# A change to a kernel

A Trainium2 kernel in raw Bass for eight cores. Each change is traced through the code before it is run; then its result is given, and at the end why.

## The inputs

From the reference program:

~~~python
kernel_name = 'mk_prb_d1_jaxref_2048_acd927'
def setup_inputs(seed: int = 0):
    np.random.seed(seed)
    _w = jnp.asarray
    def _L0_attn_setup():
        import jax, jax.numpy as jnp
        import numpy as np
        B, T, C = (2, 2048, 2048)
        H, KVH = (8, 2)
        DH = C // H
        ROPE_BASE = 10000.0
        NEG = -1000000000.0
        def _rope_tables(t, d):
            inv = 1.0 / ROPE_BASE ** (jnp.arange(0, d, 2, dtype=jnp.float32) / d)
            f = jnp.arange(t, dtype=jnp.float32)[:, None] * inv[None, :]
            cos = jnp.concatenate([jnp.cos(f), jnp.cos(f)], axis=-1)
            sin = jnp.concatenate([jnp.sin(f), jnp.sin(f)], axis=-1)
            return (cos, sin)
        def _apply_rope(x, cos, sin):
            d = x.shape[-1] // 2
            x1, x2 = (x[..., :d], x[..., d:])
            rot = jnp.concatenate([-x2, x1], axis=-1)
            return x * cos + rot * sin
        def _head_dirs():
            trig = np.array([[sx, sy, sz] for sx in (1.0, -1.0) for sy in (1.0, -1.0) for sz in (1.0, -1.0)], dtype=np.float32)
            return jnp.asarray(trig / np.sqrt(3.0))
        key = jax.random.key(seed)
        ks = jax.random.split(key, 6)
        s = 0.02
        return {'x': jax.random.normal(ks[0], (B, T, C), jnp.float32), 'Wq': jax.random.normal(ks[1], (C, H * DH), jnp.float32) * s, 'Wk': jax.random.normal(ks[2], (C, KVH * DH), jnp.float32) * s, 'Wv': jax.random.normal(ks[3], (C, KVH * DH), jnp.float32) * s, 'Wo': jax.random.normal(ks[4], (C, C), jnp.float32) * s, 'head_scales': jax.random.normal(ks[5], (H,), jnp.float32) * 0.1}
    _L0_attn_in = _L0_attn_setup()
    def _L0_ffn_setup():
        import jax, jax.numpy as jnp
        import numpy as np
        EPS = 1e-08
        def ternary_quantize(w):
            threshold = 0.7 * jnp.mean(jnp.abs(w), axis=-1, keepdims=True)
            q = jnp.where(w > threshold, 1.0, jnp.where(w < -threshold, -1.0, 0.0)).astype(w.dtype)
            return w + jax.lax.stop_gradient(q - w)
        key = jax.random.key(seed)
        k1, k2, k3 = jax.random.split(key, 3)
        B, S, D_in, D_out = (4, 2048, 2048, 2048)
        x = jax.random.normal(k1, (B, S, D_in), dtype=jnp.float32)
        bound = np.sqrt(6.0 / D_in)
        weight = jax.random.uniform(k2, (D_out, D_in), dtype=jnp.float32, minval=-bound, maxval=bound)
        bias = jax.random.normal(k3, (D_out,), dtype=jnp.float32) * 0.01
        return {'x': x, 'weight': weight, 'bias': bias}
    _L0_ffn_in = _L0_ffn_setup()
    _d = {
        "L0_attn_x": _L0_attn_in["x"],
        "L0_attn_Wq": _L0_attn_in["Wq"],
        "L0_attn_Wk": _L0_attn_in["Wk"],
        "L0_attn_Wv": _L0_attn_in["Wv"],
        "L0_attn_Wo": _L0_attn_in["Wo"],
        "L0_attn_head_scales": _L0_attn_in["head_scales"],
        "L0_ffn_weight": _L0_ffn_in["weight"],
        "L0_ffn_bias": _L0_ffn_in["bias"],
    }
    _x0 = _d["L0_attn_x"]
    _d["L0_attn_x"] = jax.random.normal(jax.random.fold_in(jax.random.key(seed), 1), (8, 2048, 2048), dtype=_x0.dtype)
    del _x0
    return _d
~~~

## The kernel

This version passes the check below. Parts that the changes do not touch are left out, as marked.

~~~python
import numpy as np
import ml_dtypes
import concourse.bass as bass
import concourse.mybir as mybir
from contextlib import ExitStack
from concourse.bass_utils import run_bass_kernel_spmd
F32 = mybir.dt.float32
BF16 = mybir.dt.bfloat16
AF = mybir.ActivationFunctionType
ALU = mybir.AluOpType
AX = mybir.AxisListType
bfd = ml_dtypes.bfloat16
B, T, C = 8, 2048, 2048
H, KVH, DH = 8, 2, 256
NT = T // 128
NCH = C // 128
NEG = -1.0e9
# ... lines 18 to 31 stand in the diff
    tb = trig.astype(bfd).astype(np.float32)
    dirs = np.zeros((128, 24), dtype=np.float32)
# ... lines 34 to 43 left out
_CONSTS = host_constants()
_CACHED = {}
def unit(u):
    h, qt = u // NT, u % NT
    return h, qt, qt // 4, qt % 4
def s_banks(u):
    _, qt, g, j = unit(u)
# ... lines 51 to 57 left out
JOBS = []
A_BANKS = 6
def _job(key, who):
    JOBS.append((key, who))
# ... lines 62 to 69 left out
for _tb in range(3):
    for _half in range(2):
        _job(("Q", 0, _tb, _half), "a")
# ... lines 73 to 115 stand in the diff
        _job(("OV", _h, _g, 0), "a")
        _job(("OV", _h, _g, 1), "a")
# ... lines 118 to 121 left out
JOB = {key: n for n, (key, _) in enumerate(JOBS)}
BANK = [n % A_BANKS if n < N_A else 4 + n % 4 for n in range(len(JOBS))]
# ... lines 124 to 129 left out
F_LIST = [key for key, _ in JOBS if key[0] == "F"]
F_NO = {key: k for k, key in enumerate(F_LIST)}
QP_NO = {key: k for k, key in enumerate(key for key, _ in JOBS if key[0] == "QP")}
# ... lines 133 to 140 stand in the diff
for _key, _who in TURNS:
    _c[_who] += 1
    TURNED.append((_who, _c[_who]))
ROPES = [("k", tb, kv) for tb in range(4) for kv in range(2)] + [("q", 0, tb) for tb in range(3)]
# ... lines 145 to 151 stand in the diff
        return JOB[("K", key[1], 2 * key[2])], JOB[("K", key[1], 2 * key[2] + 1)]
    return JOB[("Q", key[1], key[2], 0)], JOB[("Q", key[1], key[2], 1)]
def build_program():
    nc = bass.Bass("TRN2", target_bir_lowering=False)
    ap = {}
    def inp(name, shape, dt):
        ap[name] = nc.dram_tensor(name, shape, dt, kind="ExternalInput").ap()
# ... lines 159 to 162 left out
    inp("WV", [C, KVH * DH], F32)
    inp("WO", [C, C], F32)
# ... lines 165 to 178 stand in the diff
    with ExitStack() as ctx:
# ... lines 180 to 184 left out
        def new(name, cols, dt):
            size = cols * (4 if dt == F32 else 2)
            place[name] = top[0]
            top[0] += (size + 31) // 32 * 32
            assert top[0] <= nc.sbuf_usable_end, name
            return nc.alloc_sbuf_tensor_at(name, [128, cols], dt, offset=place[name])
        def over(name, cols, dt, where, shift=0):
            return nc.alloc_sbuf_tensor_at(name, [128, cols], dt, offset=place[where] + shift)
# ... lines 193 to 196 left out
        def sem(name):
            return ec(nc.semaphore(name))
# ... lines 199 to 209 stand in the diff
        eg = [new(f"eg{k}", T, BF16) for k in range(2)]
        pt = new("pt", NCH * 512, BF16)
        ptb = new("ptb", 12 * 512, BF16)
# ... lines 213 to 220 stand in the diff
        maskG = new("maskG_sb", 128, F32)
        hs = new("hs_sb", H, F32)
        hs2 = new("hs2", 2 * H, F32)
# ... lines 224 to 230 stand in the diff
        tqb = new("tqb", 4, F32)
        cm = new("cm", 2 * NT * H, F32)
        sums = [new(f"sums{k}", 8, F32) for k in range(2)]
# ... lines 234 to 254 stand in the diff
        def jbank(b):
            return ps_s[:, b * 512:(b + 1) * 512] if b < 4 else (ps_j + ps_t)[b - 4][:, :]
        def tbank(n):
            return ps_t[n % 2][:, :].bitcast(BF16)
        d_const = sem("d_const")
# ... lines 260 to 271 stand in the diff
        d_ao = [sem(f"d_ao{k}") for k in range(2)]
        d_aoT = [sem(f"d_aoT{k}") for k in range(H)]
        d_wo = [sem(f"d_wo{k}") for k in range(4)]
        d_yb = [sem(f"d_yb{k}") for k in range(NYB)]
        d_out = [sem(f"d_out{k}") for k in range(NYB)]
        p_turn = sem("p_turn")
        p_job = sem("p_job")
        p_s = sem("p_s")
        p_o = sem("p_o")
        a_turn = sem("a_turn")
        a_job = sem("a_job")
        a_sqrt = sem("a_sqrt")
        a_norm = sem("a_norm")
        a_abs = sem("a_abs")
# ... lines 286 to 288 left out
        v_job = sem("v_job")
        v_hs = sem("v_hs")
        v_st = sem("v_st")
        v_rp = sem("v_rp")
        v_cm = sem("v_cm")
        v_q = sem("v_q")
# ... lines 295 to 302 left out
        def copied(e, n):
            who, value = COPIED[n]
            e.wait_ge(a_job if who == "a" else v_job, value)
        def turned(e, n):
            who, value = TURNED[n]
            e.wait_ge(a_turn if who == "a" else v_turn, value)
# ... lines 309 to 321 stand in the diff
                    sp.wait_ge(d_y[k % 3], 16 * (k // 3))
# ... lines 323 to 357 stand in the diff
                if j == 0 and u >= 8:
                    _, _, g2, _ = unit(u - 8)
                    sp.wait_ge(p_job, JOB[("OV", unit(u - 8)[0], g2, 1)] + 1)
# ... lines 361 to 372 stand in the diff
                    else:
                        sp.wait_ge(v_cm, 2)
# ... lines 375 to 394 stand in the diff
                sp.wait_ge(d_pt[k], 16 * (NU // 4))
            for n in range(64):
                o, tb = n // 4, n % 4
                if n >= NYB:
                    sp.wait_ge(d_out[n % NYB], 16 * (n // NYB))
# ... lines 400 to 405 left out
        def _(gp):
# ... lines 407 to 410 left out
            for q in range(4):
                gp.dma_start(out=wk[:, q * 2048:(q + 1) * 2048].rearrange("p (c n) -> p c n", c=4),
                             in_=ap["WK"][q * 512:(q + 1) * 512, :].rearrange("(c p) n -> p c n", p=128)
# ... lines 414 to 439 stand in the diff
                if s >= 6 and (s - 6) % 4 == 0 and s - 3 < NU:
                    h, _, g, _ = unit(s - 3)
                    for half in range(2):
# ... lines 443 to 464 stand in the diff
                gp.dma_start(out=ap["OUTT"][o * 128:(o + 1) * 128, tb * 512:(tb + 1) * 512],
                             in_=yb[n % NYB][:]).then_inc(d_out[n % NYB], 16)
        @block.tensor
        def _(pe):
# ... lines 469 to 474 left out
            def turn(key, src, lo, cnt):
                n = TURN[key]
                if n >= 2:
                    turned(pe, n - 2)
                bank = tbank(n)
                for b in range(cnt):
                    m = pe.transpose(bank[:, b * 128:(b + 1) * 128],
                                     src[:, lo + b * 128:lo + (b + 1) * 128], ident[:])
                m.then_inc(p_turn, 1)
# ... lines 484 to 494 left out
            def by_block(key, weight, c0, c1, ready):
                n = JOB[key]
                tb = key[2] if key[0] != "K" else key[1]
                if c0 == 0:
                    ready()
                    open_job(n)
                o = jbank(BANK[n])
                for c in range(c0, c1):
                    x = (tb * NCH + c) * 512
                    m = pe.matmul(o, weight(c), xnT[:, x:x + 512], start=c == 0, stop=c == NCH - 1)
                if c1 == NCH:
                    m.then_inc(p_job, 1)
            def k_job(tb, mth):
                by_block(("K", tb, mth), lambda c: wk[:, c * 512 + mth * 128:c * 512 + mth * 128 + 128],
# ... lines 509 to 525 stand in the diff
                pe.wait_ge(v_rp, 4 * ROPE[("q", h, tb)] + 4)
                o = open_job(n)
                for j in range(4):
# ... lines 529 to 535 stand in the diff
                    for half in range(2):
# ... lines 537 to 541 left out
                            k_job(tt // 4 - 1, mth)
# ... lines 543 to 551 stand in the diff
            pe.wait_ge(v_cm, 2)
            o = open_job(JOB[("CM",)])
            for i, src in enumerate((cmx, cmn)):
                for qt in range(NT):
                    lo = (i * NT + qt) * H
                    m = pe.matmul(o[:, lo:lo + H], src[0:H, qt * 128:(qt + 1) * 128], ident[0:H, 0:H],
                                  start=True, stop=True)
# ... lines 559 to 571 stand in the diff
                if u == 0:
# ... lines 573 to 576 left out
                if j == 0:
                    pe.wait_ge(v_rp, 4 * ROPE[("q", h, g)] + 4)
                b0 = s_banks(u)[0] * 512
                q0 = qT[:, qt * 128:(qt + 1) * 128]
                q1 = qT[:, T + qt * 128:T + (qt + 1) * 128]
# ... lines 582 to 588 stand in the diff
                pe.matmul(ps_s[:, lo:lo + 128], ident[:], maskS[:], start=False, stop=True).then_inc(p_s, 1)
            def weigh(h, g, half):
# ... lines 591 to 594 left out
                o = open_job(n)
# ... lines 596 to 602 stand in the diff
            for s in range(NSLOT):
# ... lines 604 to 615 left out
            def obank(n):
                k = n % 8
# ... lines 618 to 624 stand in the diff
                    m.then_inc(p_o, 1)
            pe.wait_ge(a_es, NU)
# ... lines 627 to 634 left out
            for o in range(2, NT):
# ... lines 636 to 642 left out
                else:
                    for tb in range(4):
                        pe.wait_ge(v_o, 4 * (o - 2) + tb + 1)
                        for c in range(NCH):
# ... lines 647 to 653 stand in the diff
            def turn_x(tt):
                n = TURN[("x", tt, 1)]
                ve.wait_ge(p_turn, n + 1)
                dst = xnT[:].rearrange("p (tb c t) -> p tb c t", tb=4, c=NCH)
                lo = (tt % 4) * 128
                ve.tensor_copy(dst[:, tt // 4, 8:16, lo:lo + 128],
                               tbank(n).rearrange("p (c t) -> p c t", c=8)).then_inc(v_turn, 1)
            def rope(key):
                r = ROPE[key]
# ... lines 663 to 672 stand in the diff
                copied(ve, nA)
                copied(ve, nB)
                if key[0] == "q" and key[1] >= 1:
# ... lines 676 to 692 stand in the diff
                    v0 = 5 * tt
                    ve.wait_ge(d_xt[tt % 3], 16 * (tt // 3 + 1))
                    if tt >= 2:
                        ve.wait_ge(a_norm, tt - 1)
# ... lines 697 to 712 left out
                    v_copy(tt - 2)
# ... lines 714 to 731 stand in the diff
                k = QP_NO[key]
                o = jbank(BANK[n])
                cols = slice(h * NT + 4 * tb, h * NT + 4 * tb + 4)
                cmv = cm[:].rearrange("p (i q h) -> p i q h", i=2, h=H)
                ve.wait_ge(p_job, n + 1)
                if k >= 1:
                    ve.wait_ge(v_qp, 3 * k)
                ve.tensor_copy(qp[:, cols], o[:, 0:4]).then_inc(v_qp, 1)
                ve.scalar_tensor_tensor(tqa[:], o[:, 0:4], -1.0, cmv[:, 0, 4 * tb:4 * tb + 4, h],
                                        ALU.mult, ALU.mult).then_inc(v_qp, 1)
                ve.scalar_tensor_tensor(tqb[:], o[:, 0:4], -1.0, cmv[:, 1, 4 * tb:4 * tb + 4, h],
                                        ALU.mult, ALU.mult).then_inc(v_job, 1)
                copied(ve, n)
                ve.tensor_tensor(nmg[:, cols], tqa[:], tqb[:], ALU.min).then_inc(v_qp, 1)
            def f_copy(key):
                _, o, tb = key
                n = JOB[key]
                k = F_NO[key]
                ve.wait_ge(d_x[k % 3], 16 * (k // 3 + 1))
                ve.wait_ge(p_job, n + 1)
                ve.scalar_tensor_tensor(xy[k % 3][:], jbank(BANK[n]), bias[:, o:o + 1], xy[k % 3][:],
                                        ALU.add, ALU.add).then_inc(v_job, 1)
            copied(ve, JOB[("KP", 3)])
            ve.tensor_tensor_scan(cmx[0:H, :], kprow[0:H, :], kprow[0:H, :], -3.0e38, ALU.max, ALU.max
                                  ).then_inc(v_cm, 1)
# ... lines 757 to 763 stand in the diff
            ve.wait_ge(p_job, n + 1)
            ve.tensor_copy(cm[:], jbank(BANK[n])[:, 0:2 * NT * H]).then_inc(v_job, 1)
# ... lines 766 to 777 stand in the diff
                    ve.wait_ge(d_kpb[h % 2], 16 * (h // 2 + 1))
                if j == 0:
                    ve.wait_ge(v_qp, 3 * QP_NO[("QP", h, g)] + 3)
                if u >= 2:
                    ve.wait_ge(a_eg, u - 1)
                ve.scalar_tensor_tensor(gd[u % 2][:], kpb[h % 2][:, qt * 128:(qt + 1) * 128],
                                        qp[:, u:u + 1], maskG[:], ALU.mult, ALU.add).then_inc(v_gd, 1)
            diagonal(0)
# ... lines 786 to 791 stand in the diff
                    sm, e, g_ = sums[u % 2], es[u % 3], eg[u % 2]
# ... lines 793 to 808 left out
                if join:
# ... lines 810 to 819 stand in the diff
                    ve.tensor_scalar(e[:, 0:kl], e[:, 0:kl], sm[:, 6:7], None, ALU.mult).then_inc(v_sc, 1)
                    ve.wait_ge(v_sc, 2 * u + 2)
# ... lines 822 to 827 stand in the diff
# ... lines 828 to 831 left out
        def _(ac):
# ... lines 833 to 863 left out
            for tb in range(4):
                n = JOB[("KP", tb)]
# ... lines 866 to 901 stand in the diff
                ac.wait_ge(p_job, n + 1)
# ... lines 903 to 912 stand in the diff
                    kl = (qt + 1) * 128
                    if s >= 2:
                        ac.wait_ge(v_pc, s - 1)
                    ac.wait_ge(v_gd, s + 1)
# ... lines 917 to 926 left out
                if s < NU:
# ... lines 928 to 931 left out
                    ac.activation(es[s % 3][:, 0:kl], ps_s[:, b0:b0 + kl], AF.Exp, bias=nmx[s % 2][:],
                                  accum_out=sm[:, 0:1]).then_inc(a_es, 1)
                if s >= 6 and (s - 6) % 4 == 0 and s - 3 < NU:
# ... lines 935 to 940 stand in the diff
    x = np.ascontiguousarray(np.asarray(L0_attn_x, dtype=np.float32))
    wq = np.ascontiguousarray(np.asarray(L0_attn_Wq, dtype=np.float32))
    wk = np.ascontiguousarray(np.asarray(L0_attn_Wk, dtype=np.float32))
    wv = np.ascontiguousarray(np.asarray(L0_attn_Wv, dtype=np.float32))
    wo = np.ascontiguousarray(np.asarray(L0_attn_Wo, dtype=np.float32))
    hs = np.asarray(L0_attn_head_scales, dtype=np.float32)
    wf = np.ascontiguousarray(np.asarray(L0_ffn_weight, dtype=np.float32))
    bias = np.ascontiguousarray(np.asarray(L0_ffn_bias, dtype=np.float32).reshape(NCH, 128).T)
# ... lines 949 to 955 stand in the diff
# ... lines 956 to 970 left out
~~~

## The check

Each version is built for the chip and then run in the instruction-level simulator with its race detector on. The run must end, and the outputs must be finite and agree with the reference within bounds. A version can fail by a data race, a semaphore race, a deadlock, NaN or inf, wrong values, a read of memory that it has not written, or a refusal by the build. The simulator fills memory that was never written with NaN and refuses most reads of bytes that still belong to an earlier tile.

## Change 1, to the kernel above

~~~diff
--- before.py
+++ after.py
@@ -18,14 +18,13 @@
 SCALE = 1.0 / 16.0
 NU = H * NT
 NSLOT = NU + 3
-EARLY = 4
 def host_constants():
     d = {}
     inv = 1.0 / (10000.0 ** (np.arange(0, DH, 2, dtype=np.float64) / DH))
     t = np.arange(T, dtype=np.float64)
     f = t[:, None] * inv[None, :]
-    d["cosT"] = np.cos(f).T.astype(bfd).copy()
-    d["sinT"] = np.sin(f).T.astype(bfd).copy()
+    cs = np.stack([np.cos(f).T.astype(bfd), np.sin(f).T.astype(bfd)], axis=1)
+    d["CS"] = np.ascontiguousarray(cs.reshape(128, 2, 4, 512).transpose(2, 0, 1, 3).reshape(4, 128, 1024))
     d["ident"] = np.eye(128, dtype=bfd)
     trig = np.array([[sx, sy, sz] for sx in (1.0, -1.0) for sy in (1.0, -1.0)
                      for sz in (1.0, -1.0)], dtype=np.float64) / np.sqrt(3.0)
@@ -73,43 +72,55 @@
 _job(("CM",), "v")
 for _tb in range(3):
     _job(("QP", 0, _tb), "v")
-for _k in range(4 * EARLY):
-    _job(("F", _k // 4, _k % 4), "v")
 N_A = len(JOBS)
 def main_job(s):
     if s >= NU:
         return None
     h, qt, g, j = unit(s)
-    if j < 2 and (g == 0 or h < H - 1):
-        return ("Q", h, 3, j) if g == 0 else ("Q", h + 1, g - 1, j)
-    if h < H - 1:
-        if g >= 1 and j >= 2:
-            k = 6 * h + 2 * (g - 1) + j - 2
-            return ("F", EARLY + k // 4, k % 4)
-    elif 4 <= qt <= 9:
-        k = 6 * h + qt - 4
-        return ("F", EARLY + k // 4, k % 4)
-    return None
-def end_job(s):
-    if s >= NU:
-        return None
-    h, qt, g, j = unit(s)
-    if j == 3:
-        if g == 0:
-            return ("QP", h, 3)
-        if h < H - 1:
-            return ("QP", h + 1, g - 1)
-    return None
+    if qt < 2:
+        return ("Q", h, 3, qt)
+    if h == H - 1:
+        k = qt - 2 if qt < 6 else qt - 3 if 7 <= qt < 11 else None
+    elif g == 0:
+        k = j - 2
+    elif j < 2:
+        k = 2 * g + j
+    else:
+        return ("Q", h + 1, g - 1, j - 2)
+    return None if k is None else ("F", 2 * h + k // 4, k % 4)
 def rope_at(s):
     if s >= NU:
         return None
     h, qt, g, j = unit(s)
-    if j == 2:
-        if g == 0:
-            return (h, 3)
-        if h < H - 1:
-            return (h + 1, g - 1)
+    if qt == 2:
+        return (h, 3)
+    if j == 0 and g >= 2 and h < H - 1:
+        return (h + 1, g - 2)
+    if qt == 0 and h >= 1:
+        return (h, 2)
     return None
+def end_job(s):
+    pair = rope_at(s - 1) if s >= 1 else None
+    return ("QP",) + pair if pair else None
+def tern_step(s):
+    if s >= NU:
+        return None
+    h, qt, _, _ = unit(s)
+    if 1 <= qt <= 5:
+        return 2 * h + 1, qt - 2
+    if 8 <= qt <= 12 and h < H - 1:
+        return 2 * h + 2, qt - 9
+    return None
+def tern_load(s):
+    if s >= NU or unit(s)[0] == H - 1:
+        return None
+    h, qt, _, _ = unit(s)
+    return 2 * h + 2 if qt == 6 else 2 * h + 3 if qt == 13 else None
+def tern_turn(s):
+    if s >= NU:
+        return None
+    h, qt, _, _ = unit(s)
+    return 2 * h + 1 if qt == 6 else 2 * h + 2 if qt == 14 and h < H - 1 else None
 for _s in range(NSLOT):
     if _s >= 6 and (_s - 6) % 4 == 0 and _s - 3 < NU:
         _h, _, _g, _ = unit(_s - 3)
@@ -133,8 +144,6 @@
 TURNS = []
 for _tt in range(NT):
     TURNS += [(("x", _tt, 0), "a"), (("x", _tt, 1), "v")]
-for _o in range(NT):
-    TURNS += [(("w", _o, 0), "a"), (("w", _o, 1), "a")]
 TURN = {key: n for n, (key, _) in enumerate(TURNS)}
 _c = {"a": 0, "v": 0}
 TURNED = []
@@ -145,7 +154,10 @@
 for _s in range(NU):
     if rope_at(_s):
         ROPES.append(("q",) + rope_at(_s))
-R_A = len([key for key in ROPES if key[0] == "k" or key[1:] in ((0, 0), (0, 1), (0, 2))])
+R_A = 11
+CS_LAST = [2 * tb + 1 for tb in range(4)] + list(range(8, len(ROPES)))
+CS_TB = [tb for tb in range(4)] + [key[2] for key in ROPES[8:]]
+CS_OF = [r // 2 if r < 8 else r - 4 for r in range(len(ROPES))]
 ROPE = {key: r for r, key in enumerate(ROPES)}
 def pair_jobs(key):
     if key[0] == "k":
@@ -165,14 +177,12 @@
     inp("WF", [C, C], F32)
     inp("BIAS", [128, NCH], F32)
     inp("HS", [128, H], F32)
-    inp("cosT", [128, T], BF16)
-    inp("sinT", [128, T], BF16)
+    inp("CS", [4, 128, 1024], BF16)
     inp("ident", [128, 128], BF16)
     inp("dirs", [128, 24], BF16)
     inp("maskS", [128, 128], BF16)
     inp("maskG", [128, 128], F32)
     ap["OUTT"] = nc.dram_tensor("OUTT", [C, T], F32, kind="ExternalOutput").ap()
-    qf_dram = nc.dram_tensor("qf_dram", [NT, 128, C], BF16, kind="Internal").ap()
     kp_dram = nc.dram_tensor("kp_dram", [H, T], BF16, kind="Internal").ap()
     ao_dram = nc.dram_tensor("ao_dram", [2 * H, 128, T], BF16, kind="Internal").ap()
     y_dram = nc.dram_tensor("y_dram", [C, T], F32, kind="Internal").ap()
@@ -199,11 +209,11 @@
         xnT = new("xnT", 4 * NCH * 512, BF16)
         kT = new("kT", 4 * T, BF16)
         vt = new("vt", NT * 512, BF16)
-        wq = [new(f"wq{k}", NCH * 256, BF16) for k in range(2)]
+        wq = new("wq", NCH * 256, BF16)
+        wf = new("wf", C, F32)
         qT = new("qT", 2 * T, BF16)
-        qf = [new(f"qf{k}", C, BF16) for k in range(2)]
-        cosT = new("cosT_sb", T, BF16)
-        sinT = new("sinT_sb", T, BF16)
+        qf = new("qf", C, BF16)
+        cs = [new(f"cs{k}", 1024, BF16) for k in range(2)]
         raw0 = new("raw0", 1024, BF16)
         kpb = [new(f"kpb{k}", T, BF16) for k in range(2)]
         es = [new(f"es{k}", T, BF16) for k in range(3)]
@@ -213,8 +223,8 @@
         xy = [new(f"xy{k}", 512, F32) for k in range(3)]
         ao = [new(f"ao{k}", 512, BF16) for k in range(2)]
         gd = [new(f"gd{k}", 128, F32) for k in range(2)]
-        qst0 = over("qst0", C, BF16, "ptb")
-        raw = [raw0, over("raw1", 1024, BF16, "ptb", 4096)]
+        tern = new("tern", C, BF16)
+        ltn = new("ltn", 1024, BF16)
         ident = new("ident_sb", 128, BF16)
         dirs = new("dirs_sb", 24, BF16)
         maskS = new("maskS_sb", 128, BF16)
@@ -224,7 +234,7 @@
         bias = new("bias_sb", NCH, F32)
         bst = [new(f"bst{k}", 24, F32) for k in range(2)]
         st = [new(f"st{k}", 8, F32) for k in range(2)]
-        thr = [new(f"thr{k}", 2, F32) for k in range(2)]
+        thr = new("thr", 2, F32)
         qp = new("qp", H * NT, F32)
         nmg = new("nmg", H * NT, F32)
         tqa = new("tqa", 4, F32)
@@ -234,21 +244,21 @@
         nmx = [new(f"nmx{k}", 1, F32) for k in range(2)]
         wv = over("wv", NCH * 512, BF16, "pt")
         wk = over("wk", NCH * 512, BF16, "es0")
-        xt = [over("xt0", C, F32, "qT"), over("xt1", C, F32, "qf0"), over("xt2", C, F32, "kpb0")]
+        xt = [over("xt0", C, F32, "qT"), over("xt1", C, F32, "ptb"), over("xt2", C, F32, "kpb0")]
         xn = [over("xn0", C, BF16, "eg1"), over("xn1", C, BF16, "xy0")]
-        wf = [over("wf0", C, F32, "es0"), over("wf1", C, F32, "pt")]
-        ltn = over("ltn", C, BF16, "pt", 8192)
-        tern = [over("tern0", C, BF16, "es2"), over("tern1", C, BF16, "pt", 12288)]
-        qfa = [qf[0], qf[1], over("qfa2", C, BF16, "wq1"), over("qfa3", C, BF16, "wq1", 4096)]
-        qst = [qst0, over("qst1", C, BF16, "eg0")]
+        raw = [raw0, over("raw1", 1024, BF16, "ptb", 8192)]
         kprow = over("kprow", T, BF16, "kpb1")
         cmx = over("cmx", T, BF16, "eg0")
         cmn = over("cmn", T, BF16, "eg1")
         aoT = over("aoT", 2 * H * T, BF16, "xnT")
-        wo = [over("wo0", NCH * 512, BF16, "wq0"), over("wo1", NCH * 512, BF16, "kT"),
-              over("wo2", NCH * 512, BF16, "vt"), over("wo3", NCH * 512, BF16, "pt")]
+        wo = [[over("wo0a", 4096, BF16, "wq"), over("wo0b", 4096, BF16, "wf")],
+              [over("wo1a", 4096, BF16, "kT", 8192), over("wo1b", 4096, BF16, "vt")],
+              [over("wo2a", 4096, BF16, "kT"), over("wo2b", 4096, BF16, "vt", 8192)],
+              [over("wo3a", 4096, BF16, "pt"), over("wo3b", 4096, BF16, "pt", 8192)]]
         NYB = 10
         yb = [over(f"yb{k}", 512, F32, "es0", 2048 * k) for k in range(NYB)]
+        def kcol(kv, half, lo):
+            return ((1 - kv) * 2 + half) * T + lo
         ps_s = ec(nc.psum_tensor("ps_s", [128, 2048], F32))
         ps_j = [ec(nc.psum_tensor(f"ps_j{k}", [128, 512], F32)) for k in range(2)]
         ps_t = [ec(nc.psum_tensor(f"ps_t{k}", [128, 512], F32)) for k in range(2)]
@@ -260,12 +270,12 @@
         d_xt = [sem(f"d_xt{k}") for k in range(3)]
         d_wv = sem("d_wv")
         d_wk = sem("d_wk")
-        d_wq = [sem(f"d_wq{k}") for k in range(2)]
-        d_wf = [sem(f"d_wf{k}") for k in range(2)]
+        d_wq = sem("d_wq")
+        d_wf = sem("d_wf")
+        d_cs = [sem(f"d_cs{k}") for k in range(2)]
         d_kp = sem("d_kp")
-        d_qst = [sem(f"d_qst{k}") for k in range(2)]
         d_kpb = [sem(f"d_kpb{k}") for k in range(2)]
-        d_qf = [sem(f"d_qf{k}") for k in range(2)]
+        d_qf = sem("d_qf")
         d_x = [sem(f"d_x{k}") for k in range(3)]
         d_y = [sem(f"d_y{k}") for k in range(3)]
         d_pt = [sem(f"d_pt{k}") for k in range(4)]
@@ -309,13 +319,19 @@
         @block.sync
         def _(sp):
             for dst, src in ((ident, "ident"), (dirs, "dirs"), (maskS, "maskS"), (maskG, "maskG"),
-                             (hs, "HS"), (bias, "BIAS"), (cosT, "cosT"), (sinT, "sinT")):
+                             (hs, "HS"), (bias, "BIAS")):
                 sp.dma_start(out=dst[:], in_=ap[src][:]).then_inc(d_const, 16)
+            def load_cs(n):
+                if n >= 2:
+                    sp.wait_ge(v_rp, 4 * CS_LAST[n - 2] + 4)
+                sp.dma_start(out=cs[n % 2][:], in_=ap["CS"][CS_TB[n]]).then_inc(d_cs[n % 2], 16)
             for tt in range(NT):
                 if tt >= 3:
                     sp.wait_ge(a_norm, tt - 2)
                 sp.dma_start(out=xt[tt % 3][:], in_=ap["X"][tt * 128:(tt + 1) * 128, :]
                              ).then_inc(d_xt[tt % 3], 16)
+                if tt in (3, 4, 11, 15):
+                    load_cs((3, 4, 11, 15).index(tt))
             def load_xT(k):
                 _, o, tb = F_LIST[k]
                 if k >= 3:
@@ -323,35 +339,20 @@
                 sp.dma_start(out=xy[k % 3][:],
                              in_=ap["XT"][o * 128:(o + 1) * 128, tb * 512:(tb + 1) * 512]
                              ).then_inc(d_x[k % 3], 16)
-            for o in range(NT):
-                if o < 2:
-                    last = ("K", 3, 3) if o == 0 else ("V", NT - 1)
-                    sp.wait_ge(p_job, JOB[last] + 1)
-                else:
-                    sp.wait_ge(v_q, 3 * (o - 2) + 3)
-                sp.dma_start(out=wf[o % 2][:], in_=ap["WF"][o * 128:(o + 1) * 128, :]
-                             ).then_inc(d_wf[o % 2], 16)
-                if o == 1:
-                    sp.wait_ge(p_turn, TURN[("x", NT - 1, 1)] + 1)
-                    for k in range(2):
-                        load_xT(k)
-                if o >= 3:
-                    load_xT(o - 1)
-                if o == 3:
-                    sp.wait_ge(d_kp, 16)
-                    sp.dma_start(out=kpb[0][:], in_=kp_dram[0].partition_broadcast(128)
-                                 ).then_inc(d_kpb[0], 16)
-            nx = NT - 1
-            for k in range(2):
-                load_xT(nx)
-                nx += 1
-            def load_qf(o):
-                sp.wait_ge(p_job, JOB[("F", o - 2 if o >= EARLY + 2 else o - EARLY, 3)] + 1)
-                sp.dma_start(out=qf[o % 2][:], in_=qf_dram[o]).then_inc(d_qf[o % 2], 16)
-            for k in range(2):
-                sp.wait_ge(d_qst[k], 16 * (NT - EARLY) // 2)
-            load_qf(EARLY)
-            load_qf(EARLY + 1)
+            def turn_tern(o):
+                sp.wait_ge(v_q, 5 * o + 5)
+                if o >= 1:
+                    sp.wait_ge(p_job, JOB[("F", o - 1, 3)] + 1)
+                sp.dma_start(out=qf[:].rearrange("p (c n) -> p c n", n=128), in_=tern[:],
+                             transpose=True).then_inc(d_qf, 16)
+            sp.wait_ge(p_turn, TURN[("x", NT - 1, 1)] + 1)
+            load_xT(0)
+            load_cs(4)
+            turn_tern(0)
+            sp.wait_ge(d_kp, 16)
+            sp.dma_start(out=kpb[0][:], in_=kp_dram[0].partition_broadcast(128)).then_inc(d_kpb[0], 16)
+            for n in (5, 6, 7):
+                load_cs(n)
             def turn_p(u):
                 h, qt, g, j = unit(u)
                 dst = (pt if g % 2 else ptb)[:].rearrange("p (c q) -> p c q", q=512)
@@ -361,12 +362,19 @@
                 sp.wait_ge(v_pc, u + 1)
                 sp.dma_start(out=dst[:, 0:qt + 1, j * 128:(j + 1) * 128], in_=es[u % 3][:, 0:(qt + 1) * 128],
                              transpose=True).then_inc(d_pt[u % 4], 16)
+            next_cs = 8
             for s in range(NU + 2):
                 if s >= 2:
                     turn_p(s - 2)
                 if s >= NU:
                     continue
                 h, qt, g, j = unit(s)
+                if tern_turn(s):
+                    turn_tern(tern_turn(s))
+                if rope_at(s):
+                    if next_cs < len(CS_TB):
+                        load_cs(next_cs)
+                    next_cs += 1
                 if qt == 2 and h < H - 1:
                     if h >= 1:
                         sp.wait_ge(a_eg, NT * h)
@@ -375,20 +383,12 @@
                     sp.dma_start(out=kpb[(h + 1) % 2][:], in_=kp_dram[h + 1].partition_broadcast(128)
                                  ).then_inc(d_kpb[(h + 1) % 2], 16)
                 key = main_job(s)
-                if key and key[0] == "F":
-                    _, o, tb = key
-                    if nx < len(F_LIST):
-                        load_xT(nx)
-                        nx += 1
-                    if tb == 0 and EARLY + 2 <= o + 1 < NT:
-                        load_qf(o + 1)
-            sp.wait_ge(p_job, max(JOB[F_LIST[-1]], JOB[("Q", H - 1, 3, 1)]) + 1)
-            for h in range(H):
-                for k in range(2):
-                    sp.wait_ge(d_ao[k], 16 * 4 * (h + 1))
-                sp.dma_start(out=aoT[:, 2 * h * T:(2 * h + 2) * T].rearrange("p (c t) -> p c t", c=2),
-                             in_=ao_dram[2 * h:2 * h + 2].rearrange("c p t -> p c t")
-                             ).then_inc(d_aoT[h], 16)
+                if key and key[0] == "F" and F_NO[key] + 1 < len(F_LIST):
+                    load_xT(F_NO[key] + 1)
+            sp.wait_ge(d_ao[0], 16 * 4 * H)
+            sp.wait_ge(d_ao[1], 16 * 4 * H)
+            sp.dma_start(out=aoT[:, 2 * (H - 1) * T:].rearrange("p (c t) -> p c t", c=2),
+                         in_=ao_dram[2 * H - 2:2 * H].rearrange("c p t -> p c t")).then_inc(d_aoT[H - 1], 16)
             for k in range(3):
                 sp.wait_ge(d_y[k], 16 * len([f for f in range(len(F_LIST)) if f % 3 == k]))
             for k in range(4):
@@ -414,26 +414,32 @@
                              ).then_inc(d_wk, 16)
             def load_wq(h):
                 for q in range(4):
-                    gp.dma_start(out=wq[h % 2][:, q * 1024:(q + 1) * 1024].rearrange("p (c n) -> p c n", c=4),
+                    gp.dma_start(out=wq[:, q * 1024:(q + 1) * 1024].rearrange("p (c n) -> p c n", c=4),
                                  in_=ap["WQ"][q * 512:(q + 1) * 512, h * 256:(h + 1) * 256]
-                                 .rearrange("(c p) n -> p c n", p=128)).then_inc(d_wq[h % 2], 16)
+                                 .rearrange("(c p) n -> p c n", p=128)).then_inc(d_wq, 16)
+            def load_wf(o):
+                if o >= 1:
+                    gp.wait_ge(v_q, 5 * (o - 1) + 5)
+                for q in range(2):
+                    gp.dma_start(out=wf[:, q * 1024:(q + 1) * 1024],
+                                 in_=ap["WF"][o * 128:(o + 1) * 128, q * 1024:(q + 1) * 1024]).then_inc(d_wf, 16)
+            def load_wo(i):
+                for q in range(4):
+                    gp.dma_start(out=wo[i][q // 2][:, (q % 2) * 2048:(q % 2 + 1) * 2048]
+                                 .rearrange("p (c n) -> p c n", c=4),
+                                 in_=ap["WO"][q * 512:(q + 1) * 512, i * 512:(i + 1) * 512]
+                                 .rearrange("(c p) n -> p c n", p=128)).then_inc(d_wo[i], 16)
             load_wq(0)
             def store_y(k):
                 _, o, tb = F_LIST[k]
                 copied(gp, JOB[F_LIST[k]])
                 gp.dma_start(out=y_dram[o * 128:(o + 1) * 128, tb * 512:(tb + 1) * 512],
                              in_=xy[k % 3][:]).then_inc(d_y[k % 3], 16)
+            gp.wait_ge(a_norm, 9)
+            load_wf(0)
+            load_wf(1)
             copied(gp, JOB[("KP", 3)])
             gp.dma_start(out=kp_dram, in_=kprow[0:H, :]).then_inc(d_kp, 16)
-            for o in range(NT):
-                if o >= EARLY:
-                    turned(gp, TURN[("w", o, 1)])
-                    gp.dma_start(out=qf_dram[o], in_=qst[o % 2][:]).then_inc(d_qst[o % 2], 16)
-                if o >= 1:
-                    store_y(o - 1)
-            store_y(NT - 1)
-            gp.wait_ge(p_job, JOB[("F", EARLY - 1, 3)] + 1)
-            load_wq(1)
             for s in range(NSLOT):
                 if s >= 1 and main_job(s - 1) and main_job(s - 1)[0] == "F":
                     store_y(F_NO[main_job(s - 1)])
@@ -443,22 +449,26 @@
                         copied(gp, JOB[("OV", h, g, half)])
                         gp.dma_start(out=ao_dram[2 * h + half][:, g * 512:(g + 1) * 512],
                                      in_=ao[half][:]).then_inc(d_ao[half], 16)
-                if s < NU and s % NT == 2:
-                    h = s // NT
+                if s >= NU:
+                    continue
+                h, qt, _, _ = unit(s)
+                if qt == 2:
                     gp.wait_ge(p_job, JOB[("Q", h, 3, 1)] + 1)
-                    if h + 2 < H:
-                        load_wq(h + 2)
-                    if h == H - 1:
-                        for q in range(4):
-                            gp.dma_start(out=wo[0][:, q * 2048:(q + 1) * 2048].rearrange("p (c n) -> p c n", c=4),
-                                         in_=ap["WO"][q * 512:(q + 1) * 512, 0:512]
-                                         .rearrange("(c p) n -> p c n", p=128)).then_inc(d_wo[0], 16)
+                    if h + 1 < H:
+                        load_wq(h + 1)
+                if tern_load(s):
+                    load_wf(tern_load(s))
+                if h == 4 and qt == 8:
+                    gp.wait_ge(p_s, 4 * NT)
+                    gp.wait_ge(p_job, JOB[("OV", 3, 3, 1)] + 1)
+                    load_wo(1)
+                if h == H - 1 and qt == 7:
+                    gp.wait_ge(v_q, 5 * NT)
+                    load_wo(0)
+            gp.wait_ge(p_s, NU)
             gp.wait_ge(p_job, len(JOBS))
-            for i in range(1, 4):
-                for q in range(4):
-                    gp.dma_start(out=wo[i][:, q * 2048:(q + 1) * 2048].rearrange("p (c n) -> p c n", c=4),
-                                 in_=ap["WO"][q * 512:(q + 1) * 512, i * 512:(i + 1) * 512]
-                                 .rearrange("(c p) n -> p c n", p=128)).then_inc(d_wo[i], 16)
+            for i in range(2, 4):
+                load_wo(i)
             for n in range(64):
                 o, tb = n // 4, n % 4
                 gp.wait_ge(v_o, n + 1)
@@ -509,17 +519,12 @@
                          0, NCH, lambda: pe.wait_ge(d_wk, 16 * 4))
             def q_part(key, c0, c1):
                 _, h, tb, half = key
-                by_block(key, lambda c: wq[h % 2][:, c * 256 + half * 128:c * 256 + half * 128 + 128],
-                         c0, c1, lambda: pe.wait_ge(d_wq[h % 2], 64 * (h // 2 + 1)))
+                by_block(key, lambda c: wq[:, c * 256 + half * 128:c * 256 + half * 128 + 128],
+                         c0, c1, lambda: pe.wait_ge(d_wq, 64 * (h + 1)))
             def f_part(key, c0, c1):
                 _, o, tb = key
-                w = qfa[o] if o < EARLY else qf[o % 2]
-                def ready():
-                    if o < EARLY:
-                        turned(pe, TURN[("w", o, 1)])
-                    else:
-                        pe.wait_ge(d_qf[o % 2], 16 * ((o - EARLY) // 2 + 1))
-                by_block(key, lambda c: w[:, c * 128:(c + 1) * 128], c0, c1, ready)
+                by_block(key, lambda c: qf[:, c * 128:(c + 1) * 128], c0, c1,
+                         lambda: pe.wait_ge(d_qf, 16 * (o + 1)))
             def qp_job(key):
                 _, h, tb = key
                 n = JOB[key]
@@ -529,7 +534,7 @@
                     lo = tb * 512 + j * 128
                     m = pe.matmul(o[:, j:j + 1], qT[:, lo:lo + 128], dirs[:, h:h + 1], start=True, stop=True)
                 m.then_inc(p_job, 1)
-            pe.wait_ge(d_const, 16 * 8)
+            pe.wait_ge(d_const, 16 * 6)
             for tt in range(NT + 1):
                 if tt < NT:
                     pe.wait_ge(a_norm, tt + 1)
@@ -543,9 +548,11 @@
             for tb in range(4):
                 pe.wait_ge(v_rp, 4 * ROPE[("k", tb, 1)] + 4)
                 o = open_job(JOB[("KP", tb)])
-                pe.matmul(o[0:H, :], dirs[:, 8:16], kT[:, tb * 512:(tb + 1) * 512], start=True, stop=False)
-                pe.matmul(o[0:H, :], dirs[:, 16:24], kT[:, 2 * T + tb * 512:2 * T + (tb + 1) * 512],
-                          start=False, stop=True).then_inc(p_job, 1)
+                for kv in range(KVH):
+                    k0 = kcol(kv, 0, tb * 512)
+                    m = pe.matmul(o[0:H, :], dirs[:, 8 + 8 * kv:16 + 8 * kv], kT[:, k0:k0 + 512],
+                                  start=kv == 0, stop=kv == KVH - 1)
+                m.then_inc(p_job, 1)
             for tb in range(3):
                 for half in range(2):
                     q_part(("Q", 0, tb, half), 0, NCH)
@@ -559,13 +566,6 @@
             m.then_inc(p_job, 1)
             for tb in range(3):
                 qp_job(("QP", 0, tb))
-            for o in range(NT):
-                pe.wait_ge(v_q, 3 * o + 3)
-                for half in range(2):
-                    turn(("w", o, half), tern[o % 2], half * 1024, 8)
-                if o >= 1:
-                    f_part(F_LIST[o - 1], 0, NCH)
-            f_part(F_LIST[NT - 1], 0, NCH)
             def scores(u):
                 h, qt, g, j = unit(u)
                 kv = h // 4
@@ -582,7 +582,7 @@
                 for kt in range(g + 1):
                     w = 512 if kt < g else (j + 1) * 128
                     o = ps_s[:, b0 + kt * 512:b0 + kt * 512 + w]
-                    k0 = 2 * kv * T + kt * 512
+                    k0 = kcol(kv, 0, kt * 512)
                     pe.matmul(o, q0, kT[:, k0:k0 + w], start=True, stop=False)
                     m = pe.matmul(o, q1, kT[:, k0 + T:k0 + T + w], start=False, stop=kt < g)
                 lo = b0 + qt * 128
@@ -596,7 +596,7 @@
                 last = 4 * g + 3
                 for kc in range(last + 1):
                     q0 = max(0, kc - 4 * g) * 128
-                    v0 = kc * 512 + (h // 4) * 256 + half * 128
+                    v0 = (h // 4) * NT * 256 + kc * 256 + half * 128
                     m = pe.matmul(o[:, q0:512], vt[:, v0:v0 + 128], p[:, kc * 512 + q0:(kc + 1) * 512],
                                   start=kc == 0, stop=kc == last)
                 m.then_inc(p_job, 1)
@@ -618,7 +618,7 @@
                 return ps_s[:, k * 512:(k + 1) * 512] if k < 4 else (ps_t + ps_j)[k - 4][:, :]
             def o_mm(o, tb, c):
                 m = pe.matmul(obank(4 * o + tb),
-                              wo[o // 4][:, c * 512 + (o % 4) * 128:c * 512 + (o % 4) * 128 + 128],
+                              wo[o // 4][c // 8][:, (c % 8) * 512 + (o % 4) * 128:(c % 8) * 512 + (o % 4) * 128 + 128],
                               aoT[:, c * T + tb * 512:c * T + (tb + 1) * 512],
                               start=c == 0, stop=c == NCH - 1)
                 if c == NCH - 1:
@@ -647,7 +647,7 @@
                             o_mm(o, tb, c)
         @block.vector
         def _(ve):
-            ve.wait_ge(d_const, 16 * 8)
+            ve.wait_ge(d_const, 16 * 6)
             hs2v = hs2[:].rearrange("p (a b) -> p a b", b=2)
             ve.tensor_scalar(hs2v[:, :, 0], hs[:], -1.0, 1.0, ALU.mult, ALU.add).then_inc(v_hs, 1)
             ve.tensor_copy(hs2v[:, :, 1], hs[:]).then_inc(v_hs, 1)
@@ -663,10 +663,12 @@
                 x = raw_of(r)
                 nA, nB = pair_jobs(key)
                 tb = key[1] if key[0] == "k" else key[2]
-                cs = cosT[:, tb * 512:(tb + 1) * 512].unsqueeze(1).broadcast_to([128, 2, 512])
-                sn = sinT[:, tb * 512:(tb + 1) * 512].unsqueeze(1).broadcast_to([128, 2, 512])
+                m = CS_OF[r]
+                cos = cs[m % 2][:, 0:512].unsqueeze(1).broadcast_to([128, 2, 512])
+                sin = cs[m % 2][:, 512:1024].unsqueeze(1).broadcast_to([128, 2, 512])
                 if key[0] == "k":
-                    home = kT[:, 2 * key[2] * T:(2 * key[2] + 2) * T].rearrange("p (a t) -> p a t", a=2)
+                    k0 = kcol(key[2], 0, 0)
+                    home = kT[:, k0:k0 + 2 * T].rearrange("p (a t) -> p a t", a=2)
                 else:
                     home = qT[:].rearrange("p (a t) -> p a t", a=2)
                 out = home[:, :, tb * 512:(tb + 1) * 512]
@@ -676,17 +678,19 @@
                     ve.wait_ge(p_s, (key[1] - 1) * NT + 4 * tb + 4)
                 elif key[0] == "q":
                     ve.wait_ge(a_norm, NT)
+                ve.wait_ge(d_cs[m % 2], 16 * (m // 2 + 1))
                 x3 = x[:].rearrange("p (a t) -> p a t", a=2)
-                ve.tensor_tensor(out, x3, cs, ALU.mult).then_inc(v_rp, 1)
+                ve.tensor_tensor(out, x3, cos, ALU.mult).then_inc(v_rp, 1)
                 ve.wait_ge(v_rp, 4 * r + 1)
-                ve.tensor_tensor(x3, x3, sn, ALU.mult).then_inc(v_rp, 1)
+                ve.tensor_tensor(x3, x3, sin, ALU.mult).then_inc(v_rp, 1)
                 ve.wait_ge(v_rp, 4 * r + 2)
                 ve.tensor_tensor(out[:, 0, :], out[:, 0, :], x[:, 512:1024], ALU.subtract).then_inc(v_rp, 1)
                 ve.tensor_tensor(out[:, 1, :], out[:, 1, :], x[:, 0:512], ALU.add).then_inc(v_rp, 1)
             def v_copy(tt):
                 n = JOB[("V", tt)]
                 ve.wait_ge(p_job, n + 1)
-                ve.tensor_copy(vt[:, tt * 512:(tt + 1) * 512], jbank(BANK[n])).then_inc(v_job, 1)
+                ve.tensor_copy(vt[:].rearrange("p (kv t n) -> p kv t n", kv=KVH, n=256)[:, :, tt, :],
+                               jbank(BANK[n]).rearrange("p (kv n) -> p kv n", kv=KVH)).then_inc(v_job, 1)
             for tt in range(NT + 3):
                 if tt < NT:
                     x, b, t = xt[tt % 3], bst[tt % 2], st[tt % 2]
@@ -714,18 +718,18 @@
                 if tt >= 3 and (tt - 3) % 4 == 3:
                     for kv in range(2):
                         rope(("k", (tt - 3) // 4, kv))
-            def ternary(o):
-                w, q, t = wf[o % 2], tern[o % 2], thr[o % 2]
-                v0 = 3 * o
-                ve.wait_ge(a_abs, o + 1)
-                ve.tensor_scalar(t[:, 1:2], t[:, 0:1], 0.7 / C, None, ALU.mult).then_inc(v_q, 1)
-                ve.wait_ge(v_q, v0 + 1)
-                ve.tensor_scalar(ltn[:], w[:], -1.0, t[:, 1:2], ALU.mult, ALU.is_gt).then_inc(v_q, 1)
-                if o >= 2:
-                    ve.wait_ge(p_turn, TURN[("w", o - 2, 1)] + 1)
-                ve.wait_ge(v_q, v0 + 2)
-                ve.scalar_tensor_tensor(q[:], w[:], t[:, 1:2], ltn[:], ALU.is_gt, ALU.subtract
-                                        ).then_inc(v_q, 1)
+            def ternary(o, k):
+                v0 = 5 * o
+                lo = slice((k // 2) * 1024, (k // 2) * 1024 + 1024)
+                if k == 0:
+                    ve.wait_ge(a_abs, o + 1)
+                    ve.tensor_scalar(thr[:, 1:2], thr[:, 0:1], 0.7 / C, None, ALU.mult).then_inc(v_q, 1)
+                ve.wait_ge(v_q, v0 + k + 1)
+                if k % 2 == 0:
+                    ve.tensor_scalar(ltn[:], wf[:, lo], -1.0, thr[:, 1:2], ALU.mult, ALU.is_gt).then_inc(v_q, 1)
+                else:
+                    ve.scalar_tensor_tensor(tern[:, lo], wf[:, lo], thr[:, 1:2], ltn[:], ALU.is_gt, ALU.subtract
+                                            ).then_inc(v_q, 1)
             def qp_copy(key):
                 _, h, tb = key
                 n = JOB[key]
@@ -757,7 +761,8 @@
             ve.tensor_tensor_scan(cmn[0:H, :], kprow[0:H, :], kprow[0:H, :], 3.0e38, ALU.min, ALU.min
                                   ).then_inc(v_cm, 1)
             rope(("q", 0, 0))
-            ternary(0)
+            for k in range(4):
+                ternary(0, k)
             rope(("q", 0, 1))
             rope(("q", 0, 2))
             n = JOB[("CM",)]
@@ -766,12 +771,6 @@
             copied(ve, n)
             for tb in range(3):
                 qp_copy(("QP", 0, tb))
-            for o in range(1, NT):
-                ternary(o)
-                if o >= 2:
-                    f_copy(F_LIST[o - 2])
-            f_copy(F_LIST[NT - 2])
-            f_copy(F_LIST[NT - 1])
             def diagonal(u):
                 h, qt, g, j = unit(u)
                 if qt == 0:
@@ -786,6 +785,10 @@
             for s in range(NSLOT):
                 u = s - 1
                 join = 0 <= u < NU
+                if s >= 1 and main_job(s - 1) and main_job(s - 1)[0] == "F":
+                    f_copy(main_job(s - 1))
+                if s >= 1 and end_job(s - 1):
+                    qp_copy(end_job(s - 1))
                 if join:
                     h, qt, _, _ = unit(u)
                     kl = (qt + 1) * 128
@@ -810,10 +813,6 @@
                     ve.wait_ge(v_sm, 3 * u + 2)
                     ve.tensor_tensor(sm[:, 6:8], sm[:, 4:6], hs2[:, 2 * h:2 * h + 2], ALU.mult
                                      ).then_inc(v_sm, 1)
-                if s >= 1 and main_job(s - 1) and main_job(s - 1)[0] == "F":
-                    f_copy(main_job(s - 1))
-                if s >= 1 and end_job(s - 1):
-                    qp_copy(end_job(s - 1))
                 if join:
                     ve.wait_ge(v_sm, 3 * u + 3)
                     ve.tensor_scalar(g_[:, 0:kl], g_[:, 0:kl], sm[:, 7:8], None, ALU.mult).then_inc(v_sc, 1)
@@ -822,6 +821,8 @@
                     ve.tensor_tensor(e[:, 0:kl], e[:, 0:kl], g_[:, 0:kl], ALU.add).then_inc(v_pc, 1)
                 if rope_at(s):
                     rope(("q",) + rope_at(s))
+                if tern_step(s) and tern_step(s)[1] >= 0:
+                    ternary(*tern_step(s))
             for n in range(64):
                 ve.wait_ge(d_yb[n % NYB], 16 * (n // NYB + 1))
                 ve.wait_ge(p_o, n + 1)
@@ -866,36 +867,14 @@
                 ac.wait_ge(p_job, n + 1)
                 ac.copy(kprow[0:H, tb * 512:(tb + 1) * 512], jbank(BANK[n])[0:H, :]).then_inc(a_job, 1)
             def row_sum(o):
-                ac.wait_ge(d_wf[o % 2], 16 * (o // 2 + 1))
-                if o >= 2:
-                    ac.wait_ge(p_turn, TURN[("w", o - 2, 1)] + 1)
-                    ac.wait_ge(v_q, 3 * (o - 2) + 3)
-                ac.activation(tern[o % 2][:], wf[o % 2][:], AF.Abs, accum_out=thr[o % 2][:, 0:1]
-                              ).then_inc(a_abs, 1)
-            def turn_w(o):
-                for half in range(2):
-                    n = TURN[("w", o, half)]
-                    ac.wait_ge(p_turn, n + 1)
-                    if o >= EARLY:
-                        if half == 0 and o >= EARLY + 2:
-                            ac.wait_ge(d_qst[o % 2], 16 * ((o - EARLY) // 2))
-                        if half == 0 and o == EARLY + 1:
-                            ac.wait_ge(p_job, JOB[("CM",)] + 1)
-                        dst = qst[o % 2]
-                    else:
-                        dst = qfa[o]
-                    ac.copy(dst[:, half * 1024:(half + 1) * 1024], tbank(n)).then_inc(a_turn, 1)
+                ac.wait_ge(d_wf, 32 * (o + 1))
+                if o >= 1:
+                    ac.wait_ge(d_qf, 16 * o)
+                ac.activation(tern[:], wf[:], AF.Abs, accum_out=thr[:, 0:1]).then_inc(a_abs, 1)
             row_sum(0)
             for tb in range(3):
                 for half in range(2):
                     pair_copy(("q", 0, tb), half)
-                if tb == 0:
-                    row_sum(1)
-            for o in range(2, NT + 2):
-                if o >= 2:
-                    turn_w(o - 2)
-                if o < NT:
-                    row_sum(o)
             def out_copy(h, g, half):
                 n = JOB[("OV", h, g, half)]
                 m = 4 * h + g
@@ -903,10 +882,6 @@
                 if m >= 1:
                     ac.wait_ge(d_ao[half], 16 * m)
                 ac.copy(ao[half][:], jbank(BANK[n])).then_inc(a_job, 1)
-            ac.wait_ge(v_q, 3 * NT)
-            ac.wait_ge(p_turn, TURN[("w", NT - 1, 1)] + 1)
-            for k in range(2):
-                ac.wait_ge(d_qst[k], 16 * (NT - EARLY) // 2)
             for s in range(NSLOT):
                 if s < NU:
                     h, qt, g, j = unit(s)
@@ -935,6 +910,15 @@
                     oh, _, og, _ = unit(s - 3)
                     out_copy(oh, og, 0)
                     out_copy(oh, og, 1)
+                if tern_step(s) and tern_step(s)[1] < 0:
+                    row_sum(tern_step(s)[0])
+                if s >= NU - 5 and s < NU + 2:
+                    k = s - NU + 5
+                    ac.wait_ge(p_job, JOB[F_LIST[-1]] + 1)
+                    for half in range(2):
+                        ac.wait_ge(d_ao[half], 16 * 4 * (k + 1))
+                    ac.dma_start(out=aoT[:, 2 * k * T:(2 * k + 2) * T].rearrange("p (c t) -> p c t", c=2),
+                                 in_=ao_dram[2 * k:2 * k + 2].rearrange("c p t -> p c t")).then_inc(d_aoT[k], 16)
     return nc
 def _prepare(L0_attn_x, L0_attn_Wq, L0_attn_Wk, L0_attn_Wv, L0_attn_Wo,
              L0_attn_head_scales, L0_ffn_weight, L0_ffn_bias):
@@ -949,7 +933,7 @@
     hs_rep = np.ascontiguousarray(np.broadcast_to(hs[None, :], (128, H)))
     base = {
         "WQ": wq, "WK": wk, "WV": wv, "WO": wo, "WF": wf, "BIAS": bias, "HS": hs_rep,
-        "cosT": _CONSTS["cosT"], "sinT": _CONSTS["sinT"], "ident": _CONSTS["ident"],
+        "CS": _CONSTS["CS"], "ident": _CONSTS["ident"],
         "dirs": _CONSTS["dirs"], "maskS": _CONSTS["maskS"], "maskG": _CONSTS["maskG"],
     }
     in_maps = []
~~~

### Trace

1. The hunks, in order.
   - Constants: `EARLY` goes; `cosT`/`sinT` become `CS` of shape [4,128,1024].
   - Schedule: `main_job`, `rope_at` and `end_job` are rewritten; `tern_step`, `tern_load` and `tern_turn` are added; the 32 "w" turns leave `TURNS`.
   - `R_A`, `CS_LAST`, `CS_TB` and `CS_OF` are set; `qf_dram` goes.
   - SBUF: single `wq`, `wf`, `qf`, `tern`, `ltn`, `thr`; two `cs`; `xt1` and `raw1` move to `ptb`; `wo` becomes eight halves; `kcol` swaps the kv order in `kT`.
   - Sync: `load_cs`, and `turn_tern` as a DMA transpose. GpSimd: `load_wf`, `load_wo`.
   - PE: K and V indexing, `f_part`. Vector: `ternary` in four steps, `f_copy`/`qp_copy` earlier in the slot. Scalar: `row_sum` in slots, `aoT` loads.

2. Constants. `np.stack(..., axis=1)` gives [128,2,2048], then (128,2,4,512), then transposed (4,128,2,512). Row tb therefore holds cos in columns 0:512 and sin in 512:1024, which is what `rope` slices. Correct.

3. Schedule coverage, h=0. Slots qt 0,1 do Q(0,3). F(0,0..3) fall at qt 2,3,4,5; F(1,0..3) at 8,9,12,13. Q(1,0) is at 6,7, Q(1,1) at 10,11, Q(1,2) at 14,15. For h=7, F(14,·) is at qt 2–5 and F(15,·) at 7–10. All 64 F jobs appear once, in `F_NO` order. Ropes follow their Q pair by one slot: qt 2, 8, 12 and the next head's 0. That makes 8+7·3=29, plus 3 early ones, 32 q ropes.

4. Does an OV job sharing a slot with a Q job (qt 6, 10, 14) break the Scalar copy order? JOBS puts OV first. `out_copy` runs late in slot s. The Q copy stands in left-out lines 917–926, so its slot index is not shown. A rope one slot after its second Q job suits a copy of `main_job(s-1)`, which would come after `out_copy`; no printed line contradicts that order.

5. cs ring. `CS_LAST` begins 1,3,5,7,8,9,10,11. `load_cs(2)` waits `v_rp` 8, met by the tb 0 ropes at Vector tt=6; `load_cs(3)` waits 16, met at tt=10. Their xt tiles are already issued, so there is no cycle. `load_cs(4)` waits 24. `load_cs(6)` waits 36 (rope 8) and `load_cs(7)` waits 40 (rope 9, using cs 5, already loaded). In slots, the rope 11+i slot issues load 8+i after rope 10+i, so the loader stays one ahead. The last trip skips past 36 entries. Reads wait `d_cs[m % 2]` at 16*(m//2+1). Closed.

6. Could turning early tern block the queue that must free it? Sync runs `turn_tern(0)` waiting `v_q` 5, before the `d_kp` wait. Vector reaches `ternary(0)` after rope (q,0,0), whose cs 4 was issued earlier. `row_sum(0)` needs `d_wf` 32 from `load_wf(0)`. GpSimd's `load_wf(1)` waits `v_q` 5, then stores `kp_dram`; nothing before `ternary(0)` needs that store. Then `load_cs(5)` feeds rope 9. It advances.

7. Ternary counts. Step k=0 raises `v_q` by two, k=1,2,3 by one each: five per o. Step k waits 5o+k+1, so `ltn` is written before read and the k=2 rewrite waits for the k=1 reader. The Trainium skill says Vector's drain does not make same-engine read-after-write safe; these semaphores supply it. `thr` and `tern` reuse: `row_sum(o)` waits `d_qf` 16·o, which follows `v_q` 5o. Middle trip, h=3: row_sum(7) at qt 1, ternary qt 2–5, turn qt 6 after F(6,3) at qt 5; `load_wf(8)` at qt 6 waits `v_q` 40, met at qt 5; row_sum(8) at qt 8; turn 8 at qt 14 after F(7,3) at qt 13. Last: o=15 loaded at h=6 qt 13, turned at h=7 qt 6, used from qt 7. `d_wf` waits for both DMAs, 32 per o, with one o in flight.

8. DMA transpose. tern [128,2048] bf16 into `qf` viewed as p,c,n gives W transposed per 128 columns, as `f_part` slices it. The skill's DMA page warns that two transposing streams corrupt each other; `turn_p` and `turn_tern` are both issued from Sync, one stream. `qf` overwrite waits `p_job` of F(o-1,3).

9. K/V layout. kv 0 occupies kT bytes 8192–16384; `scores` adds T for the second half, matching `kcol`. `vt` uses kv·4096+t·256 on write and read. KP pairs dirs 8:16 with kv 0, as before. `load_wo(1)` at h=4 waits `p_s` 64 and OV(3,3,1), the final readers of kv 0; wo1a takes bytes 8192–16384 of kT and wo1b 0–8192 of vt. `load_wo(0)` overwrites wq and wf after Q(7,3,1) and `v_q` 80. wo2 and wo3 wait for `p_s` NU and all jobs.

10. Aliases. `xt1` fills ptb bytes 0–8192 and `raw1` 8192–10240 of 12288, disjoint. With `R_A`=11 unchanged in value, `raw1` should be finished before P is turned; `raw_of` is left out. Removed Scalar waits guarded es and pt against old wf and qst overlays, which no longer exist; the old wk readers in es precede `p_s` 1 in PE order. eg rewriting waits `v_gd`, after the CM copy.

11. `aoT` on Scalar: slots 123–129 load k=0–6 after the last F job (slot 122), which is xnT's last reader, and after `d_ao` 64(k+1). Each ao buffer is refilled only after its prior store, so that threshold has one meaning. Sync takes head 7.

12. wq: `load_wq(h+1)` at qt 2 waits Q(h,3,1); Q(h+1,0,0) waits `d_wq` 64(h+2) in its h. Space: wq, qf and cos/sin free 16384 bytes, wf, tern and ltn add 14336, so the total falls.

13. Vector order: `f_copy`, `qp_copy` before the join wait on PE slot s-1, whose QP waits rope at s-2. No back edge appears. PSUM: after the last x turns, PE waits on `v_rp` of later ropes, which follow Vector's bank reads and Scalar's copies; `open_job` and the u==0 waits are left out but derive from `N_A` and `BANK`.

14. `d_const` falls to 16·6 in PE and Vector; no Scalar or GpSimd wait on it is printed. No fault found. The riskiest new access is `row_sum` overwriting the single `tern`, closed by `ac.wait_ge(d_qf, 16 * o)`. A pass is the forecast, with left-out copy order the residual risk.

Verdict before the run: it passes the check (chance of passing: 82 in 100).

### Result

The version passed the check. It also gave the right result on a Trainium2 chip.

## Why change 1 passed

A near version deadlocked:

~~~text
DeadlockException: Deadlock detected!
simulate(): machine quiescent with 5 timeline(s) still parked — deadlock:
  Core 0: DVE waits for SP, SP waits for DVE.
  Core 0: DVE is stuck at I-8146 (EventSemaphore, just before kernel.py:682): d_cs0 (Sem108) is 48 and must be >= 64. SP I-179 (DMACopy, kernel.py:327) would add 16, but comes 3 instructions after I-176, where SP is stuck; 14 more instructions would add to it.
  Core 0: SP is stuck at I-176 (EventSemaphore, just before kernel.py:362): v_pc (Sem181) is 0 and must be >= 1. DVE I-8197 (TensorTensor, kernel.py:820) would add 1, but comes 51 instructions after I-8146, where DVE is stuck; 127 more instructions would add to it.
[cut]
~~~

From that version to this one:

~~~diff
--- before.py
+++ after.py
@@ -352,5 +352,6 @@
             sp.wait_ge(d_kp, 16)
             sp.dma_start(out=kpb[0][:], in_=kp_dram[0].partition_broadcast(128)).then_inc(d_kpb[0], 16)
-            load_cs(5)
+            for n in (5, 6, 7):
+                load_cs(n)
             def turn_p(u):
                 h, qt, g, j = unit(u)
@@ -362,5 +363,5 @@
                 sp.dma_start(out=dst[:, 0:qt + 1, j * 128:(j + 1) * 128], in_=es[u % 3][:, 0:(qt + 1) * 128],
                              transpose=True).then_inc(d_pt[u % 4], 16)
-            next_cs = 6
+            next_cs = 8
             for s in range(NU + 2):
                 if s >= 2:
~~~

The place that broke in the near version was the two-slot `cs` ring. Three q ropes run before Vector's slot loop: r = 8, 9, 10. `CS_OF` gives them cs 4, 5, 6, so `rope(("q", 0, 2))` waits `d_cs[0]` at 16*(6 // 2 + 1) = 64.

The near version issued only `load_cs(5)` there and began the slot loop with `next_cs = 6`. Cs 6 was then due at the first slot with `rope_at(s)`, s = 2. In that slot Sync first runs `turn_p(0)`, which waits `v_pc` 1. Vector raises `v_pc` only inside its slot loop, after the rope that wants cs 6. The message shows this cycle: `d_cs0` is 48 and must be >= 64, while SP waits on `v_pc` at 0.

`for n in (5, 6, 7)` closes it. `load_cs(6)` waits `v_rp` 36 and `load_cs(7)` waits 40, both raised by ropes 8 and 9 before the loop. With `next_cs = 8`, the slot of rope 11+i loads cs 8+i once rope 10+i is done, and rope 11+i itself uses cs 7+i, issued earlier.

The rule comes from the code and the message: a load queued behind a wait on Vector must not feed a Vector instruction that comes before the one that ends that wait.

The trace in hindsight. The forecast was right. Step 5 decided it: it gives `load_cs(6)` its wait of 36 and `load_cs(7)` its wait of 40, before the slots, and finds the loader one ahead; both recount correctly. Step 10 is false in "guarded es and pt against old wf and qst overlays": the old qst overlays lay on `ptb` and `eg0`, while `wf`, `tern` and `ltn` lay on es and pt. Step 1 is false in saying that `raw1` moves to `ptb`: it lay there before, at byte 4096, and only its offset changes, to 8192. Step 14 names `row_sum` as the riskiest access; its closing line does hold. Steps 4, 10 and 13 rested partly on left-out lines (the Q copy slot, `raw_of`, `open_job`); the pass settles those doubts for the checker, and the chip gave the right result.

To carry over. When whole-table constants become a two-slot ring fed from an in-order queue, list every use before the main loop and check that its load stands ahead of the queue's first wait on the consumer's loop.
